# A change to a kernel

A Trainium2 kernel in raw Bass. Each change is traced through the code before it is run; then its result is given, and at the end why.

## The inputs

From the reference program:

~~~python
kernel_name = 'mk_vit_tower_cls_d2_tok_img1024_r4_108501'
~~~

The reference program's inputs, by name, type and shape:

~~~text
x: float32 [8, 1, 512, 256]
cls_tok: float32 [1, 1, 256]
L0_tok_w_qkv: float32 [768, 256]
L0_tok_b_qkv: float32 [768]
L0_tok_w_out: float32 [256, 256]
L0_tok_b_out: float32 [256]
L0_attn_W_alpha_w: float32 [256, 256]
L0_attn_W_alpha_b: float32 [256]
L0_attn_W_B_w: float32 [256, 256]
L0_attn_W_B_b: float32 [256]
L0_attn_W_C_w: float32 [256, 256]
L0_attn_W_C_b: float32 [256]
L0_attn_D_param: float32 [256]
L0_attn_ln_w: float32 [256]
L0_attn_ln_b: float32 [256]
L0_ffn_w1: float32 [1024, 256]
L0_ffn_conv_w: float32 [1024, 1, 3]
L0_ffn_conv_b: float32 [1024]
L0_ffn_w2: float32 [256, 1024]
L1_attn_W_in: float32 [1024, 256]
L1_attn_conv_w: float32 [512, 1, 4]
L1_attn_conv_b: float32 [512]
L1_attn_A_log: float32 [512, 16]
L1_attn_W_dt: float32 [512, 64]
L1_attn_b_dt: float32 [512]
L1_attn_W_B: float32 [16, 256]
L1_attn_W_C: float32 [16, 256]
L1_attn_W_out: float32 [256, 512]
L1_ffn_w_gate: float32 [1024, 256]
L1_ffn_w_up: float32 [1024, 256]
L1_ffn_w_down: float32 [256, 1024]
~~~

## The kernel

This version passes the check below. Parts that the changes do not touch are left out, as marked.

~~~python
from contextlib import ExitStack
import numpy as np
import concourse.bass as bass
from concourse import mybir
F32 = mybir.dt.float32
BF16 = mybir.dt.bfloat16
ALU = mybir.AluOpType
ACT = mybir.ActivationFunctionType
AX_X = mybir.AxisListType.X
RMAX = bass.bass_isa.ReduceOp.max
RADD = bass.bass_isa.ReduceOp.add
B, S, D = 8, 512, 256
T = S + 1
P = 128
KT = D // P
H, HD = 16, 16
HG = 4
NG = H // HG
QT = S // P
HID = 1024
HT = HID // P
DI, NS, DTR = 512, 16, 64
DT = DI // P
PAIR = 2
TURNS = B // PAIR
EPS = 1e-5
QMAX = 127.0
ROUND = 1.5 * 2.0 ** 23
SPLIT = T // 2 + 1
BANK = 512
ROWS_MAX = 6 * HD
KROWS = ROWS_MAX + 3
Q_PARTS = (0, 0, 1, 0, 1, 2)
K_PARTS = (0, 1, 0, 2, 1, 0)
VEC = {}
# ... lines 36 to 41 left out
NVEC = _n
SETUP_POOL = 6
SETUP_DVE = 5 + 5 + 2 + 15 + 1
Q_STEPS = (3, 3, 4, 5)
def plan_fills():
    order = []
    def each(*names):
        for p in range(PAIR):
            order.extend((n, p) for n in names)
    def ln(q):
        each(f"mean{q}")
        each(f"var{q}")
    for p in range(PAIR):
        order.extend((n, p) for n in ("q0", "q1", "k0", "k1", "v0", "v1"))
    for q in (0, 1):
        ln(q)
# ... lines 58 to 72 left out
FILLS = {}
for _i, _f in enumerate(plan_fills()):
    FILLS[_f] = (_i % 4, _i // 4)
NFILL = [sum(1 for s, _ in FILLS.values() if s == k) for k in range(4)]
NGRP = PAIR * NG
HEADS = PAIR * H
LAG_ST, LAG_PV = 6, 10
STEPS = HEADS + LAG_PV
O_STEP = LAG_PV + H + 2
def plan_units():
    u = []
    for s in range(STEPS):
        if s >= HG and s % HG == 0 and s <= HEADS:
            u.append(("M", s // HG - 1))
        if s < HEADS:
            u += [("S", s, t) for t in range(QT)]
        if s == O_STEP:
            u += [("O", 0, 0), ("O", 0, 1)]
    u += [("O", 1, 0), ("O", 1, 1)]
    return u
UNITS = {k: i for i, k in enumerate(plan_units())}
def build(nc, x, w, scratch, out):
    with ExitStack() as ctx:
        def sb(name, shape, dt=F32):
            return ctx.enter_context(nc.sbuf_tensor(name, shape, dt))
        sems = {}
        class Signal:
            def __init__(self, name, per):
                self.sem = ctx.enter_context(nc.semaphore(name))
                self.per, self.seen, self.name = per, 0, name
                sems[name] = self
            def by(self, ins, n=1):
                self.seen += n
                return ins.then_inc(self.sem, n)
            def wait(self, eng, k):
                assert 0 < k <= self.per, (self.name, k)
                eng.wait_ge(self.sem, k)
# ... lines 110 to 129 left out
        onorm = sb("onorm", [P, NG, S])
        osb = sb("osb", [P, S]); lsum = sb("lsum", [P, S])
        negmax = sb("negmax", [P, HG * QT]); nm_rest = sb("nm_rest", [P, HG * QT])
        nm_parts = sb("nm_parts", [P, 96], BF16)
        nm_rows = sb("nm_rows", [96, P], BF16)
        bcp = sb("bcp", [96, PAIR, T + 1], BF16)
        big = sb("big", [P, 2 * (2 * HT * T + 16)])
        mid = sb("mid", [P, PAIR * 4 * DT * T])
        probs = big[:, 0:2 * HG * QT * S].rearrange("p (b j k q) -> p b j k q", b=2, j=HG, k=QT)
        qkf = big[:, 0:PAIR * 4 * S].rearrange("p (b t q) -> p b t q", b=PAIR, t=4)
        mb = mid[:, 0:H * S].bitcast(BF16)
        q_stack = mb[:, 0:H * S].rearrange("p (h q) -> p h q", h=H)
        k_stack = mb[:, H * S:2 * H * S].rearrange("p (h q) -> p h q", h=H)
        vaug = mid[:, H * S:H * S + PAIR * QT * H * 32].rearrange("p (b k h e) -> p b k h e", b=PAIR, k=QT, h=H)
        o_ = H * S + PAIR * QT * H * 32
        parts = mid[:, o_:o_ + 3 * 2 * S].bitcast(BF16).rearrange("p (c t q) -> p c t q", c=3, t=4)
        xin = big[:, 2 * HG * QT * S - PAIR * KT * S:2 * HG * QT * S].rearrange("p (b k q) -> p b k q", b=PAIR, k=KT)
        W8 = HT * T
        def big8(p, n):
            o = p * 2 * W8 + n * W8
            return big[:, o:o + W8].rearrange("p (c t) -> p c t", c=HT)
        def big_un(p):
            o = p * 2 * W8
            return big[:, o:o + KT * T].rearrange("p (c t) -> p c t", c=KT)
        def big_sq(p):
            o = p * 2 * W8 + KT * T
            return big[:, o:o + KT * T].rearrange("p (c t) -> p c t", c=KT)
        def big4(p, n):
            o = p * 2 * W8 + 2 * KT * T + n * DT * T
            return big[:, o:o + DT * T].rearrange("p (c t) -> p c t", c=DT)
        def mid2(p, n):
            o = p * 4 * DT * T + n * KT * T
            return mid[:, o:o + KT * T].rearrange("p (c t) -> p c t", c=KT)
        def mid1(p, n):
            o = p * 4 * DT * T + n * T
            return mid[:, o:o + T]
        def mid4(p, n):
            o = p * 4 * DT * T + n * DT * T
            return mid[:, o:o + DT * T].rearrange("p (c t) -> p c t", c=DT)
        def mid_bf(p, n, c):
            o = p * 4 * DT * T + n * KT * T
            return mid[:, o:o + c * T // 2 + c % 2].bitcast(BF16)[:, 0:c * T].rearrange("p (c t) -> p c t", c=c)
        W4 = DT * T
        def st(n, i):
            o = ((0, 2, 5)[n] + i % (2, 3, 2)[n]) * W4
            return big[:, o:o + W4].rearrange("p (c t) -> p c t", c=DT)
        def c_row(i):
            o = 7 * W4 + (i % 2) * T
            return big[:, o:o + T]
        psum = ctx.enter_context(nc.psum_tensor("psum", [P, 8 * BANK], F32))
        def slot(name, p, rows=P):
            s, _ = FILLS[name, p]
            o = s * 2 * BANK + BANK - SPLIT
            return psum[0:rows, o:o + T]
        def flat_slot(name, p):
            s, _ = FILLS[name, p]
            return psum[:, s * 2 * BANK:s * 2 * BANK + BANK]
        def unit(key):
            b = UNITS[key] % 3
            return psum[:, b * BANK:(b + 1) * BANK]
        def st_unit(v):
            o = (3 + 2 * (v % 2)) * BANK
            return psum[:, o:o + 2 * BANK].rearrange("p (k q) -> p k q", k=2)
        pv_bank = psum[:, 7 * BANK:8 * BANK]
        Y0 = 254
        y_psum = psum[:, Y0:Y0 + W4]
        Y_CUTS = [0] + [k * BANK - Y0 for k in range(1, 5)] + [W4]
# ... lines 197 to 199 left out
        turn_start = ctx.enter_context(nc.semaphore("turn_start"))
        pe_done, act_done, dve_done, pool_done = (
            ctx.enter_context(nc.semaphore(f"{n}_done")) for n in ("pe", "act", "dve", "pool"))
        weights_in = ctx.enter_context(nc.semaphore("weights_in"))
        raw_in = ctx.enter_context(nc.semaphore("raw_in"))
        setup_pool = ctx.enter_context(nc.semaphore("setup_pool"))
        setup_dve = ctx.enter_context(nc.semaphore("setup_dve"))
        setup_act = ctx.enter_context(nc.semaphore("setup_act"))
# ... lines 208 to 216 left out
        stacked = [[Signal(f"stacked{p}{t}", 12 * 16) for t in range(2)] for p in range(PAIR)]
        unit_full = Signal("unit_full", len(UNITS))
        unit_free = Signal("unit_free", len(UNITS))
        nm_done = Signal("nm_done", 5 * NGRP)
        nm_stacked = Signal("nm_stacked", 3 * 16 * NGRP)
        st_full = Signal("st_full", 2 * HG * NGRP)
        probs_ready = Signal("probs_ready", 2 * HG * NGRP)
        pv_done = Signal("pv_done", NGRP)
        o_copied = Signal("o_copied", NGRP)
        l_shuffled = Signal("l_shuffled", NGRP)
        l_inverse = Signal("l_inverse", 2 * NGRP)
        o_normed = Signal("o_normed", NGRP)
        cls_ready = Signal("cls_ready", PAIR)
        ln_centered = Signal("ln_centered", n_ln)
# ... lines 231 to 279 left out
        def col(name, k=0):
            return vec[:, VEC[name] + k:VEC[name] + k + 1]
        def chunks(name_ap):
            return ((0, SPLIT), (SPLIT, T))
        def q_of(q, p):
            return q * PAIR + p + 1
        numbers = [sig.sem.num for sig in sems.values()]
        signal_range = range(min(numbers), max(numbers) + 1)
        assert not {s.num for s in (turn_start, pe_done, act_done, dve_done, pool_done, weights_in, raw_in, setup_pool, setup_dve, setup_act)} & set(signal_range)
        def q_step(q, p, n):
            return PAIR * sum(Q_STEPS[:q]) + p * Q_STEPS[q] + n
        readers = {}
        for p in range(PAIR):
            for c, name in enumerate(("q0", "q1", "k0", "k1")):
                readers[name, p] = (qk_high, 4 * p + c + 1)
            for q in range(5):
# ... lines 296 to 315 left out
        def wait_full(eng, name, p):
            s, n = FILLS[name, p]
            full[s].wait(eng, n + 1)
        block = ctx.enter_context(nc.Block())
        @block.sync
        def _(sp):
# ... lines 322 to 332 left out
            with sp.Fori(0, TURNS) as i:
                for p in range(PAIR):
                    x_in[p].by(sp.dma_start(xin[:, p], x[i * PAIR + p].rearrange("k p q -> p k q")), 16)
                def store_parts(p):
                    qk_high.wait(sp, 4 * p + 4)
                    qk_rest.wait(sp, 3 * p + 3)
                    parts_stored[p].by(sp.dma_start(scratch[p].rearrange("c t p q -> p c t q"), parts), 16)
                def stack(p, t):
                    for dst, slots, t0 in ((q_stack, Q_PARTS, 0), (k_stack, K_PARTS, 2)):
                        for n, part in enumerate(slots):
                            stacked[p][t].by(sp.dma_start(
                                dst[HD * n:HD * n + HD, 8 * t:8 * t + 8, :],
                                scratch[p, part, t0 + t].rearrange("(h d) q -> d h q", d=HD)), 16)
                def stack_max(g):
                    unit_free.wait(sp, UNITS["M", g] + 1)
                    h0 = HG * (g % NG)
                    for c in range(3):
                        nm_stacked.by(sp.dma_start(q_stack[ROWS_MAX + c:ROWS_MAX + c + 1, h0:h0 + HG, :],
                                                   nm_rows[32 * c:32 * c + HG * QT, :]), 16)
                store_parts(0)
                parts_stored[0].wait(sp, 16)
# ... lines 354 to 367 left out
                stored.wait(sp, 16 * PAIR)
                sp.nop(nofuse=True)
                sp.sem_clear(signal_range)
                sp.nop().then_inc(turn_start, 1)
        @block.tensor
        def _(pe):
            pe.wait_ge(setup_pool, SETUP_POOL)
            pe.wait_ge(setup_dve, SETUP_DVE)
            pe.wait_ge(weights_in, 16 * n_plain)
            with pe.Fori(0, TURNS) as i:
                pe.wait_ge(turn_start, i + 1)
                pe.nop(nofuse=True)
                def slot_free(name, p):
                    s, n = FILLS[name, p]
                    if n:
                        sig, k = readers[in_slot[s, n - 1]]
                        sig.wait(pe, k)
                def fill(name, p, products, rows=P):
                    slot_free(name, p)
                    o = slot(name, p, rows)
                    for a, b in ((0, SPLIT), (SPLIT, T)):
                        for n, (lhs, rhs) in enumerate(products):
                            mm = nc.tensor.matmul(o[:, a:b], lhs, rhs[:, a:b], start=(n == 0),
                                                  stop=(n == len(products) - 1))
                    full[FILLS[name, p][0]].by(mm)
                def layer_norm(q, stream):
                    for p in range(PAIR):
                        if q == 1:
                            ln_normed.wait(pe, q_of(0, p))
                        elif q == 2:
                            h1_ready.wait(pe, 2 * p + 2)
                        elif q == 3:
                            h_ready.wait(pe, 2 * p + 2)
                        elif q == 4:
                            h3_ready.wait(pe, 2 * p + 2)
                        else:
                            cls_ready.wait(pe, p + 1)
                            unit_free.wait(pe, UNITS["O", p, 1] + 1)
                        fill(f"mean{q}", p, [(mean_w[:, :], stream(p)[:, k]) for k in range(KT)])
                    for p in range(PAIR):
                        ln_squared.wait(pe, q_of(q, p))
                        sq = big_sq(p) if q == 3 else mid2(p, 2)
                        fill(f"var{q}", p, [(mean_w[:, :], sq[:, k]) for k in range(KT)])
                for p in range(PAIR):
                    x_in[p].wait(pe, 16)
                    for name, wt, c in (("q0", wq, 0), ("q1", wq, 1), ("k0", wk, 0), ("k1", wk, 1)):
                        slot_free(name, p)
                        for k in range(KT):
                            mm = nc.tensor.matmul(flat_slot(name, p), wt[:, k, c * P:(c + 1) * P], xin[:, p, k],
                                                  start=(k == 0), stop=(k == KT - 1))
                        full[FILLS[name, p][0]].by(mm)
                    for c in range(2):
                        slot_free(f"v{c}", p)
                        o = flat_slot(f"v{c}", p).rearrange("p (t e) -> p t e", t=2)
                        for t in range(2):
                            q0 = (2 * c + t) * P
                            for k in range(KT):
                                mm = nc.tensor.matmul(o[:, t], xin[:, p, k, q0:q0 + P], wv[:, k],
                                                      start=(k == 0), stop=(k == KT - 1))
                        full[FILLS[f"v{c}", p][0]].by(mm)
                qk_high.wait(pe, 4 * PAIR)
                v_ready.wait(pe, 2 * PAIR)
                pads.wait(pe, 2)
                def unit_ready(key):
                    if UNITS[key] >= 3:
                        unit_free.wait(pe, UNITS[key] - 2)
                def scores(h):
                    if h % 8 == 0:
                        stacked[h // H][h % H // 8].wait(pe, 12 * 16)
                    for t in range(QT):
                        unit_ready(("S", h, t))
                        unit_full.by(nc.tensor.matmul(unit(("S", h, t)), q_stack[0:ROWS_MAX, h % H, t * P:(t + 1) * P],
                                                      k_stack[0:ROWS_MAX, h % H, :], start=True, stop=True))
                def shifted(h):
                    if h % HG == 0:
                        nm_stacked.wait(pe, 48 * (h // HG + 1))
                    for u in range(2):
                        v = 2 * h + u
                        if v >= 2:
                            probs_ready.wait(pe, v - 1)
                        for t in range(2):
                            k0 = (2 * u + t) * P
                            mm = nc.tensor.matmul(st_unit(v)[:, t], k_stack[0:KROWS, h % H, k0:k0 + P],
                                                  q_stack[0:KROWS, h % H, :], start=True, stop=True)
                        st_full.by(mm)
                def values(g, t):
                    if t == 0:
                        probs_ready.wait(pe, 2 * HG * (g + 1))
                        if g:
                            o_copied.wait(pe, g)
                    for j in range(HG):
                        mm = nc.tensor.matmul(pv_bank[32 * j:32 * j + 32, :], vaug[:, g // NG, t, HG * (g % NG) + j],
                                              probs[:, g % 2, j, t], start=(t == 0), stop=(t == QT - 1))
                    if t == QT - 1:
                        pv_done.by(mm)
                def project(p):
                    o_normed.wait(pe, NG * (p + 1))
                    for c in range(KT):
                        unit_ready(("O", p, c))
                        for g in range(NG):
                            mm = nc.tensor.matmul(unit(("O", p, c)), wo[:, g, c * P:(c + 1) * P], onorm[:, g],
                                                  start=(g == 0), stop=(g == NG - 1))
                        unit_full.by(mm)
                for s in range(STEPS):
                    if s >= HG and s % HG == 0 and s <= HEADS:
                        g = s // HG - 1
                        unit_ready(("M", g))
                        nm_done.wait(pe, 5 * (g + 1))
                        unit_full.by(nc.tensor.transpose(unit(("M", g))[0:96, 0:P // 2].bitcast(BF16), nm_parts[:, :],
                                                         identb[:, :]))
                    if s < HEADS:
                        scores(s)
                    if 0 <= s - LAG_ST < HEADS:
                        shifted(s - LAG_ST)
                    if s >= LAG_PV:
                        values((s - LAG_PV) // HG, (s - LAG_PV) % HG)
                    if s == O_STEP:
                        project(0)
                project(1)
                unit_free.wait(pe, len(UNITS))
                probs_ready.wait(pe, 2 * HG * NGRP)
                o_copied.wait(pe, NGRP)
                layer_norm(0, lambda p: hres[:, p])
                layer_norm(1, lambda p: mid2(p, 0))
                for p in range(PAIR):
                    affine.wait(pe, 2 * p + 2)
                    for name, wt in (("a", wa), ("u", wB)):
                        for c in range(KT):
                            fill(f"{name}{c}", p, [(wt[:, k, c * P:(c + 1) * P], mid2(p, 1)[:, k]) for k in range(KT)])
                for p in range(PAIR):
                    l0_scanned.wait(pe, p + 1)
                    for c in range(KT):
                        fill(f"c{c}", p, [(wC[:, k, c * P:(c + 1) * P], mid2(p, 5)[:, k]) for k in range(KT)])
                layer_norm(2, lambda p: hres[:, p])
                for p in range(PAIR):
                    q_ready.wait(pe, q_of(0, p))
                    for c in range(HT):
                        fill(f"f{c}", p, [(w1[:, k, c * P:(c + 1) * P], mid_bf(p, 1, 2)[:, k]) for k in range(KT)])
                for p in range(PAIR):
                    q_ready.wait(pe, q_of(1, p))
                    for c in range(KT):
                        fill(f"g{c}", p, [(w2[:, k, c * P:(c + 1) * P], mid_bf(p, 5, HT)[:, k]) for k in range(HT)])
                layer_norm(3, lambda p: hres[:, p])
                for p in range(PAIR):
                    ln_normed.wait(pe, q_of(3, p))
                    for c in range(DT):
                        fill(f"x{c}", p, [(wx[:, k, c * P:(c + 1) * P], big_un(p)[:, k]) for k in range(KT)])
                for p in range(PAIR):
                    for c in range(DT):
                        fill(f"z{c}", p, [(wz[:, k, c * P:(c + 1) * P], big_un(p)[:, k]) for k in range(KT)])
                for p in range(PAIR):
                    fill("bc", p, [(wbc[:, k], big_un(p)[:, k]) for k in range(KT)], rows=96)
                for p in range(PAIR):
                    for c in range(DT):
                        fill(f"d{c}", p, [(wdt[:, c * P:(c + 1) * P], big_un(p)[0:DTR, 0])])
                sp_pre.wait(pe, DT * PAIR)
                bc_split.wait(pe, 6 * PAIR)
                def spread_row(k, r, o0, a, b):
                    return nc.tensor.matmul(psum[:, o0:o0 + b - a], sel[:, r:r + 1].broadcast_to([96, P]),
                                            bcp[:, k // NS, a:b], start=True, stop=True)
                def spread_b(k):
                    if k:
                        b_used.wait(pe, k)
                    for a, b in ((0, SPLIT), (SPLIT, T)):
                        mm = spread_row(k, k % NS, B0 + a, a, b)
                    b_spread.by(mm)
                def spread_c(k, part):
                    if k or part:
                        c_copied.wait(pe, 2 * k + part)
                    a, b = ((0, SPLIT), (SPLIT, T))[part]
                    c_spread.by(spread_row(k, NS + k % NS, 7 * BANK, a, b))
                for k in range(2):
# ... lines 540 to 544 left out
                for k in range(PAIR * NS):
# ... lines 546 to 548 left out
                    hc_ready.wait(pe, k + 1)
                    if n == 0 and k:
                        gated.wait(pe, k // NS)
                    flat = st(2, k).rearrange("p c t -> p (c t)")
                    for m, (a, b) in enumerate(zip(Y_CUTS, Y_CUTS[1:])):
                        mm = nc.tensor.matmul(y_psum[:, a:b], ident[:, :], flat[:, a:b],
                                              start=(n == 0), stop=(n == NS - 1))
                        if m == 1 and k + 2 < PAIR * NS:
                            spread_c(k + 2, 1)
                        if m == 2 and k + 4 < PAIR * NS:
                            spread_b(k + 4)
                    y_summed.by(mm)
                gated.wait(pe, PAIR)
                c_copied.wait(pe, 2 * NS * PAIR)
                b_used.wait(pe, NS * PAIR)
                for p in range(PAIR):
                    for c in range(KT):
                        fill(f"w{c}", p, [(wout[:, k, c * P:(c + 1) * P], mid4(p, 0)[:, k]) for k in range(DT)])
                layer_norm(4, lambda p: hres[:, p])
                for p in range(PAIR):
                    q_ready.wait(pe, q_of(2, p))
                    for c in range(HT):
                        for name, wt in (("G", wg), ("U", wu)):
                            fill(f"{name}{c}", p, [(wt[:, k, c * P:(c + 1) * P], mid_bf(p, 1, 2)[:, k]) for k in range(KT)])
                for p in range(PAIR):
                    q_ready.wait(pe, q_of(3, p))
                    for c in range(KT):
                        fill(f"y{c}", p, [(wd[:, k, c * P:(c + 1) * P], mid_bf(p, 5, HT)[:, k]) for k in range(HT)])
                for s in range(4):
                    full[s].wait(pe, NFILL[s])
                pe.drain().then_inc(pe_done, 1)
        @block.scalar
        def _(act):
            def run(o, a, func, **kw):
                return nc.scalar.activation(o, a, func, **kw)
            act.wait_ge(weights_in, 16 * n_plain)
            act.wait_ge(setup_dve, 1)
            run(aneg[:, :], vec[:, VEC["alog"]:VEC["alog"] + DT * NS], ACT.Exp).then_inc(setup_act, 1)
            act.wait_ge(setup_dve, SETUP_DVE)
            with act.Fori(0, TURNS) as i:
                act.wait_ge(turn_start, i + 1)
                act.nop(nofuse=True)
                def layer_norm(q):
                    for p in range(PAIR):
                        ln_centered.wait(act, q_of(q, p))
                        xc = big_un(p) if q == 3 else mid2(p, 1 if q == 1 else 0)
                        sq = big_sq(p) if q == 3 else mid2(p, 2)
                        ln_squared.by(run(sq, xc, ACT.Square))
                    for p in range(PAIR):
                        wait_full(act, f"var{q}", p)
                        ln_rstd.by(run(mid1(p, 14), slot(f"var{q}", p), ACT.Ln, bias=eps[:, 0:1]))
                    for p in range(PAIR):
                        ln_rstd.wait(act, 2 * PAIR * q + p + 1)
                        ln_rstd.by(run(mid1(p, 14), mid1(p, 14), ACT.Exp, scale=-0.5))
                for p in range(PAIR):
                    for c, name in enumerate(("q0", "q1", "k0", "k1")):
                        bias = col("bq" if c < 2 else "bk", c % 2)
                        wait_full(act, name, p)
                        qk_f32.by(run(qkf[:, p, c], flat_slot(name, p), ACT.Identity, bias=bias))
                        if c == 0 and p:
                            parts_stored[p - 1].wait(act, 16)
                        qk_high.by(run(parts[:, 0, c], flat_slot(name, p), ACT.Identity, bias=bias))
                qk_rest.wait(act, 3 * PAIR)
                full[FILLS["v1", PAIR - 1][0]].wait(act, FILLS["v1", PAIR - 1][1] + 1)
                for s in range(LAG_ST, STEPS + 2):
                    h = s - LAG_ST
                    if h < HEADS:
                        for u in range(2):
                            v = 2 * h + u
                            st_full.wait(act, v + 1)
                            if h >= 2 * HG and h % HG == 0 and u == 0:
                                pv_done.wait(act, h // HG - 1)
                            probs_ready.by(run(probs[:, h // HG % 2, h % HG, 2 * u:2 * u + 2], st_unit(v), ACT.Exp,
                                               scale=HD ** -0.5))
                    r, k = divmod(s - LAG_PV - HG, HG)
                    if r >= 0 and k == 0:
                        pv_done.wait(act, r + 1)
                        if r:
                            o_normed.wait(act, r)
                        o_copied.by(run(osb[:, :], pv_bank, ACT.Copy))
                    if r >= 0 and k == 1:
                        l_shuffled.wait(act, r + 1)
                        l_inverse.by(run(lsum[:, :], lsum[:, :], ACT.Ln))
                        l_inverse.wait(act, 2 * r + 1)
                        l_inverse.by(run(lsum[:, :], lsum[:, :], ACT.Exp, scale=-1.0))
                layer_norm(0)
                layer_norm(1)
                for p in range(PAIR):
                    ln_normed.wait(act, q_of(1, p))
                    for c in range(KT):
                        affine.by(run(mid2(p, 1)[:, c], mid2(p, 1)[:, c], ACT.Identity, bias=col("lnb", c),
                                      scale=col("lnw", c)))
                pads.wait(act, 4)
                for p in range(PAIR):
                    for c in range(KT):
                        wait_full(act, f"a{c}", p)
                        alpha_ready.by(run(mid2(p, 3)[:, c, 1:T], slot(f"a{c}", p)[:, 1:T], ACT.Sigmoid, bias=col("ba", c)))
                    for c in range(KT):
                        wait_full(act, f"u{c}", p)
                        u_ready.by(run(mid2(p, 4)[:, c], slot(f"u{c}", p), ACT.Identity, bias=col("bB", c)))
                layer_norm(2)
                for p in range(PAIR):
                    for c in range(HT + 2):
                        if c < HT:
                            f_deq.wait(act, HT * p + c + 1)
                            f_mid.by(run(big8(p, 1)[:, c], big8(p, 0)[:, c], ACT.Identity, bias=col("cb", c),
                                         scale=col("cw", 3 * c + 1)))
                        if c >= 2:
                            f_tap.wait(act, 2 * (HT * p + c - 2) + 2)
                            f_silu.by(run(big8(p, 1)[:, c - 2], big8(p, 1)[:, c - 2], ACT.Silu))
                layer_norm(3)
                for p in range(PAIR):
                    for c in range(DT):
                        wait_full(act, f"x{c}", p)
                        m_tap0.by(run(mid4(p, 0)[:, c], slot(f"x{c}", p), ACT.Identity, bias=col("mb", c),
                                      scale=col("mw", 4 * c + 3)))
                for p in range(PAIR):
                    for c in range(DT):
                        wait_full(act, f"z{c}", p)
                        z_silu.by(run(mid4(p, 1)[:, c], slot(f"z{c}", p), ACT.Silu))
                for p in range(PAIR):
                    for c in range(DT):
                        m_tap.wait(act, 3 * (DT * p + c) + 3)
                        m_silu.by(run(mid4(p, 0)[:, c], mid4(p, 0)[:, c], ACT.Silu))
                for p in range(PAIR):
                    for c in range(DT):
                        wait_full(act, f"d{c}", p)
                        sp_pre.by(run(mid4(p, 2)[:, c], slot(f"d{c}", p), ACT.Identity, bias=col("bdt", c)))
                for p in range(PAIR):
                    sp_pre.wait(act, DT * (p + 1))
                    sp_act.by(run(mid4(p, 3), mid4(p, 2), ACT.Abs))
                for p in range(PAIR):
                    sp_act.wait(act, p + 1)
                    sp_act.by(run(mid4(p, 3), mid4(p, 3), ACT.Exp, scale=-1.0))
                for p in range(PAIR):
                    sp_act.wait(act, PAIR + p + 1)
                    sp_act.by(run(big4(p, 0), mid4(p, 3), ACT.Ln, bias=1.0))
                dt_ready.wait(act, PAIR)
                bc_split.wait(act, 6 * PAIR)
                pads.wait(act, 6)
                for p in range(PAIR):
                    for n in range(NS):
# ... lines 691 to 693 left out
                        for c in range(DT):
                            decay.by(run(st(0, k)[:, c, 1:T], mid4(p, 2)[:, c, 1:T], ACT.Exp,
                                         scale=aneg[:, c * NS + n:c * NS + n + 1]))
                        if k >= 2:
                            hc_ready.wait(act, k - 1)
                        for part, (a, b) in enumerate(((0, SPLIT), (SPLIT, T))):
                            c_spread.wait(act, 2 * k + part + 1)
                            c_copied.by(run(c_row(k)[:, a:b], c_psum[:, 0:b - a], ACT.Copy))
                layer_norm(4)
                for p in range(PAIR):
                    for c in range(HT):
                        g_deq.wait(act, HT * p + c + 1)
                        g_silu.by(run(big8(p, 0)[:, c], big8(p, 0)[:, c], ACT.Silu))
                g_silu.wait(act, HT * PAIR)
                act.drain().then_inc(act_done, 1)
        @block.vector
        def _(dve):
            V = nc.vector
            def affine2(o, a, s1, s2, op0, op1=ALU.bypass):
                return V.tensor_scalar(o, a, s1, s2, op0, op1)
            def over_channels(row, tiles=KT):
                return row.unsqueeze(1).broadcast_to([P, tiles, T])
# ... lines 716 to 726 left out
            for n, raw in enumerate(raws):
                V.tensor_reduce(wsum[:, n:n + 1], raw, AX_X, ALU.add, apply_absolute_value=True).then_inc(setup_dve, 1)
                done += 1
            dve.wait_ge(setup_pool, SETUP_POOL + 1)
# ... lines 731 to 752 left out
            with dve.Fori(0, TURNS) as i:
                dve.wait_ge(turn_start, i + 1)
                dve.nop(nofuse=True)
                def layer_norm(q, stream):
                    xc = [big_un(p) if q == 3 else mid2(p, 1 if q == 1 else 0) for p in range(PAIR)]
                    for p in range(PAIR):
                        wait_full(dve, f"mean{q}", p)
                        ln_centered.by(V.tensor_tensor(xc[p], stream(p), over_channels(slot(f"mean{q}", p)), ALU.subtract))
                    for p in range(PAIR):
                        ln_rstd.wait(dve, 2 * PAIR * q + PAIR + p + 1)
                        ln_normed.by(V.tensor_tensor(xc[p], xc[p], over_channels(mid1(p, 14)), ALU.mult))
                def absmax(q, p, a):
                    absmax_part.by(V.tensor_reduce(mid1(p, 6), a.rearrange("p c t -> p t c"), AX_X, ALU.max,
                                                   apply_absolute_value=True))
                def quantise(q, p, a, y, o, tiles):
                    absmax_all.wait(dve, q_of(q, p))
                    m, step, inv = mid1(p, 15), mid1(p, 7), mid1(p, 8)
                    n = 0
                    def next_step(ins):
                        nonlocal n
                        q_scale.by(ins)
                        n += 1
                        q_scale.wait(dve, q_step(q, p, n))
# ... lines 776 to 791 left out
                def add_ffn(f, name):
                    for p in range(PAIR):
                        for c in range(KT):
                            wait_full(dve, f"{name}{c}", p)
                            res_scaled.by(V.tensor_tensor(mid2(p, 2)[:, c], slot(f"{name}{c}", p), mid1(p, 9), ALU.mult))
                        for c in range(KT):
                            res_scaled.wait(dve, 2 * PAIR * f + 2 * p + c + 1)
                            h_ready.by(V.tensor_tensor(hres[:, p, c], hres[:, p, c], mid2(p, 2)[:, c], ALU.add))
                for p in range(PAIR):
                    cls_ready.by(V.tensor_copy(hres[:, p, :, 0], vec[:, VEC["cls"]:VEC["cls"] + 2]))
                for p in range(PAIR):
                    qk_f32.wait(dve, 4 * p + 4)
                    qk_high.wait(dve, 4 * p + 4)
                    qk_rest.by(V.tensor_tensor(qkf[:, p], qkf[:, p], parts[:, 0], ALU.subtract))
                    qk_rest.wait(dve, 3 * p + 1)
                    qk_rest.by(V.tensor_copy(parts[:, 1], qkf[:, p]))
                    qk_rest.wait(dve, 3 * p + 2)
                    qk_rest.by(V.tensor_tensor(parts[:, 2], qkf[:, p], parts[:, 1], ALU.subtract))
                    for c in range(2):
                        wait_full(dve, f"v{c}", p)
                        v_ready.by(V.tensor_tensor(
                            vaug[:, p, 2 * c:2 * c + 2, :, 0:HD],
                            flat_slot(f"v{c}", p).rearrange("p (t h e) -> p t h e", t=2, h=H),
                            bv[:, :].rearrange("p (h e) -> p h e", h=H).unsqueeze(1).broadcast_to([P, 2, H, HD]), ALU.add))
                def take_max(h):
                    for t in range(QT):
                        unit_full.wait(dve, UNITS["S", h, t] + 1)
                        k = h % HG * QT + t
                        if k == 0 and h:
                            nm_done.wait(dve, 5 * (h // HG))
                        unit_free.by(V.tensor_reduce(negmax[:, k:k + 1], unit(("S", h, t)), AX_X, ALU.max, negate=True))
                def split_max(g):
                    unit_free.wait(dve, UNITS["S", HG * g + HG - 1, QT - 1] + 1)
                    w_ = HG * QT
                    hi, mi, lo = (nm_parts[:, 32 * c:32 * c + w_] for c in range(3))
                    if g:
                        unit_full.wait(dve, UNITS["M", g - 1] + 1)
                    nm_done.by(V.tensor_copy(hi, negmax[:, :]))
                    nm_done.wait(dve, 5 * g + 1)
                    nm_done.by(V.tensor_tensor(nm_rest[:, :], negmax[:, :], hi, ALU.subtract))
                    nm_done.wait(dve, 5 * g + 2)
                    nm_done.by(V.tensor_copy(mi, nm_rest[:, :]))
                    nm_done.wait(dve, 5 * g + 3)
                    nm_done.by(V.tensor_tensor(nm_rest[:, :], nm_rest[:, :], mi, ALU.subtract))
                    nm_done.wait(dve, 5 * g + 4)
                    nm_done.by(V.tensor_copy(lo, nm_rest[:, :]))
                for s in range(STEPS + 2):
                    if s >= HG and s % HG == 0 and s <= HEADS:
                        g = s // HG - 1
                        unit_full.wait(dve, UNITS["M", g] + 1)
                        if g:
                            nm_stacked.wait(dve, 48 * g)
                        unit_free.by(V.tensor_copy(nm_rows[:, :], unit(("M", g))[0:96, 0:P // 2].bitcast(BF16)))
                    if s < HEADS:
                        take_max(s)
                        if s % HG == HG - 1:
                            split_max(s // HG)
                    r, k = divmod(s - LAG_PV - HG, HG)
                    if r >= 0 and k == 0:
                        o_copied.wait(dve, r + 1)
                        l_shuffled.by(V.stream_shuffle(lsum[:, :], osb[:, :], mask=[16 + k % 16 for k in range(32)]))
                    if s in (O_STEP, STEPS + 1):
                        p = 0 if s == O_STEP else 1
                        for c in range(KT):
                            unit_full.wait(dve, UNITS["O", p, c] + 1)
                            unit_free.by(affine2(hres[:, p, c, 1:T], unit(("O", p, c)), col("bo", c), None, ALU.add))
                layer_norm(0, lambda p: hres[:, p])
                layer_norm(1, lambda p: mid2(p, 0))
                for p in range(PAIR):
                    alpha_ready.wait(dve, 2 * p + 2)
                    u_ready.wait(dve, 2 * p + 2)
                    l0_scanned.by(V.tensor_tensor_scan(
                        mid2(p, 5).rearrange("p c t -> p (c t)"), mid2(p, 3).rearrange("p c t -> p (c t)"),
                        mid2(p, 4).rearrange("p c t -> p (c t)"), 0.0, ALU.mult, ALU.add))
                for p in range(PAIR):
                    for c in range(KT):
                        wait_full(dve, f"c{c}", p)
                        h1_part.by(V.scalar_tensor_tensor(out=hres[:, p, c], in0=slot(f"c{c}", p), scalar=col("bC", c),
                                                          in1=hres[:, p, c], op0=ALU.add, op1=ALU.add))
                    for c in range(KT):
                        h1_part.wait(dve, 2 * p + c + 1)
                        h1_ready.by(V.scalar_tensor_tensor(out=hres[:, p, c], in0=mid2(p, 0)[:, c], scalar=col("Dp", c),
                                                           in1=hres[:, p, c], op0=ALU.mult, op1=ALU.add))
                layer_norm(2, lambda p: hres[:, p])
                for p in range(PAIR):
                    ln_normed.wait(dve, q_of(2, p))
                    absmax(0, p, mid2(p, 0))
                for p in range(PAIR):
                    quantise(0, p, mid2(p, 0), mid2(p, 2), mid_bf(p, 1, 2), KT)
                for p in range(PAIR):
                    hd, acc = big8(p, 0), big8(p, 1)
                    def scale_back(c):
                        wait_full(dve, f"f{c}", p)
                        f_deq.by(V.tensor_tensor(hd[:, c], slot(f"f{c}", p), mid1(p, 9), ALU.mult))
                    scale_back(0)
                    scale_back(1)
                    for c in range(HT):
                        k = HT * p + c
                        f_mid.wait(dve, k + 1)
                        f_tap.by(V.scalar_tensor_tensor(out=acc[:, c, 1:T], in0=hd[:, c, 0:T - 1], scalar=col("cw", 3 * c),
                                                        in1=acc[:, c, 1:T], op0=ALU.mult, op1=ALU.add))
                        if c + 2 < HT:
                            scale_back(c + 2)
                        f_tap.wait(dve, 2 * k + 1)
                        f_tap.by(V.scalar_tensor_tensor(out=acc[:, c, 0:T - 1], in0=hd[:, c, 1:T], scalar=col("cw", 3 * c + 2),
                                                        in1=acc[:, c, 0:T - 1], op0=ALU.mult, op1=ALU.add))
                    if p:
                        f_silu.wait(dve, HT * p)
                        absmax(1, p - 1, big8(p - 1, 1))
                f_silu.wait(dve, HT * PAIR)
                absmax(1, PAIR - 1, big8(PAIR - 1, 1))
                for p in range(PAIR):
                    quantise(1, p, big8(p, 1), big8(p, 0), mid_bf(p, 5, HT), HT)
                add_ffn(0, "g")
# ... lines 906 to 944 left out
                def spread(k):
                    b_spread.wait(dve, k + 1)
                    if k >= 3:
                        hc_ready.wait(dve, k - 2)
                    b_used.by(V.tensor_tensor(st(1, k), mid4(k // NS, 3), over_channels(b_psum, DT), ALU.mult))
                def gate(p):
                    y_summed.wait(dve, NS * (p + 1))
                    gated.by(V.tensor_tensor(mid4(p, 0), y_psum.rearrange("p (c t) -> p c t", c=DT), mid4(p, 1),
                                             ALU.mult))
                dtx_ready.wait(dve, PAIR)
                spread(0)
                for k in range(PAIR * NS):
                    if k + 1 < PAIR * NS:
                        spread(k + 1)
                    if k % NS == 1 and k > NS:
                        gate(k // NS - 1)
                    decay.wait(dve, DT * (k + 1))
# ... lines 962 to 993 left out
        def _(pool):
            G = nc.gpsimd
# ... lines 996 to 1007 left out
            with pool.Fori(0, TURNS) as i:
                pool.wait_ge(turn_start, i + 1)
                pool.nop(nofuse=True)
                def reduce_absmax(q):
                    for p in range(PAIR):
                        absmax_part.wait(pool, q_of(q, p))
                        absmax_all.by(G.partition_all_reduce(mid1(p, 15), mid1(p, 6), P, RMAX))
                pads.by(G.memset(k_stack[ROWS_MAX:KROWS, :, :], 1.0))
                pads.wait(pool, 1)
                pads.by(G.memset(vaug[:, :, :, :, HD:32].rearrange("p b k h e -> p (b k h) e"), 1.0))
                for g in range(NGRP):
                    l_inverse.wait(pool, 2 * g + 2)
                    if g == NG:
                        unit_full.wait(pool, UNITS["O", 0, 1] + 1)
                    o_normed.by(G.tensor_tensor(onorm[:, g % NG], osb[:, :], lsum[:, :], ALU.mult))
                for p in range(PAIR):
                    if p == 0:
                        pv_done.wait(pool, NGRP)
                    pads.by(G.memset(mid2(p, 3)[:, :, 0:1], 0.0))
                reduce_absmax(0)
# ... lines 1028 to 1046 left out
                pool.drain().then_inc(pool_done, 1)
        for sig in sems.values():
            assert sig.seen == sig.per, (sig.name, sig.seen, sig.per)
_WEIGHTS = ["w1", "w2", "wg", "wu", "wd", "wq", "wk", "wv", "wo", "wa", "wB", "wC", "wx", "wz", "wbc", "wout", "wdt",
            "vec", "bv"]
def kernel(**inputs):
# ... lines 1053 to 1089 left out
    x = nc.dram_tensor("in_x", (B, KT, P, S), F32, kind="ExternalInput").ap()
    w = {}
    for name in _WEIGHTS:
        arrays[f"in_{name}"] = _np.ascontiguousarray(ws[name])
        w[name] = nc.dram_tensor(f"in_{name}", ws[name].shape, F32, kind="ExternalInput").ap()
    scratch = nc.dram_tensor("scratch", (PAIR, 3, 4, P, S), BF16, kind="Internal").ap()
    out = nc.dram_tensor("out_0", (B, KT, P, T), F32, kind="ExternalOutput").ap()
# ... lines 1097 to 1101 left out
~~~

## The check

Each version is built for the chip and then run in the instruction-level simulator with its race detector on. The run must end, and the outputs must be finite and agree with the reference within bounds. A version can fail by a data race, a semaphore race, a deadlock, NaN or inf, wrong values, a read of memory that it has not written, or a refusal by the build. The simulator fills memory that was never written with NaN and refuses most reads of bytes that still belong to an earlier tile.

## Change 1, to the kernel above

~~~diff
--- before.py
+++ after.py
@@ -431,24 +431,21 @@
                 def unit_ready(key):
                     if UNITS[key] >= 3:
                         unit_free.wait(pe, UNITS[key] - 2)
-                def scores(h):
-                    if h % 8 == 0:
+                def scores(h, t):
+                    if h % 8 == 0 and t == 0:
                         stacked[h // H][h % H // 8].wait(pe, 12 * 16)
-                    for t in range(QT):
-                        unit_ready(("S", h, t))
-                        unit_full.by(nc.tensor.matmul(unit(("S", h, t)), q_stack[0:ROWS_MAX, h % H, t * P:(t + 1) * P],
-                                                      k_stack[0:ROWS_MAX, h % H, :], start=True, stop=True))
-                def shifted(h):
-                    if h % HG == 0:
+                    unit_ready(("S", h, t))
+                    unit_full.by(nc.tensor.matmul(unit(("S", h, t)), q_stack[0:ROWS_MAX, h % H, t * P:(t + 1) * P],
+                                                  k_stack[0:ROWS_MAX, h % H, :], start=True, stop=True))
+                def shifted(h, t):
+                    v = 2 * h + t // 2
+                    if h % HG == 0 and t == 0:
                         nm_stacked.wait(pe, 48 * (h // HG + 1))
-                    for u in range(2):
-                        v = 2 * h + u
-                        if v >= 2:
-                            probs_ready.wait(pe, v - 1)
-                        for t in range(2):
-                            k0 = (2 * u + t) * P
-                            mm = nc.tensor.matmul(st_unit(v)[:, t], k_stack[0:KROWS, h % H, k0:k0 + P],
-                                                  q_stack[0:KROWS, h % H, :], start=True, stop=True)
+                    if t % 2 == 0 and v >= 2:
+                        probs_ready.wait(pe, v - 1)
+                    mm = nc.tensor.matmul(st_unit(v)[:, t % 2], k_stack[0:KROWS, h % H, t * P:(t + 1) * P],
+                                          q_stack[0:KROWS, h % H, :], start=True, stop=True)
+                    if t % 2:
                         st_full.by(mm)
                 def values(g, t):
                     if t == 0:
@@ -475,12 +472,13 @@
                         nm_done.wait(pe, 5 * (g + 1))
                         unit_full.by(nc.tensor.transpose(unit(("M", g))[0:96, 0:P // 2].bitcast(BF16), nm_parts[:, :],
                                                          identb[:, :]))
-                    if s < HEADS:
-                        scores(s)
-                    if 0 <= s - LAG_ST < HEADS:
-                        shifted(s - LAG_ST)
-                    if s >= LAG_PV:
-                        values((s - LAG_PV) // HG, (s - LAG_PV) % HG)
+                    for t in range(QT):
+                        if s < HEADS:
+                            scores(s, t)
+                        if 0 <= s - LAG_ST < HEADS:
+                            shifted(s - LAG_ST, t)
+                        if s >= LAG_PV and t == 1:
+                            values((s - LAG_PV) // HG, (s - LAG_PV) % HG)
                     if s == O_STEP:
                         project(0)
                 project(1)
~~~

### Trace

1. The diff, in order.
- Hunk 1, `scores(h, t)`: one query tile per call. It touches `unit` banks 0-2, `unit_full`, `unit_free` and `stacked`.
- Hunk 1, `shifted(h, t)`: one key tile per call, with `v = 2 * h + t // 2`. It touches `st_unit` banks 3-6, `nm_stacked`, `probs_ready` and `st_full`.
- Hunk 2, the step loop: for t in 0..3 it runs scores, then shifted, and at `t == 1` runs `values`. `values` itself is unchanged (bank 7, `probs_ready`, `o_copied`, `pv_done`).

2. Constants. H=16 and PAIR=2 give HEADS=32. HG=4 gives NGRP=8. `LAG_ST, LAG_PV = 6, 10` gives STEPS=42, and O_STEP=28. The inner index t shadows nothing that is read later.

3. Do the slices in `shifted` stay the same? The old code had `k0 = (2 * u + t) * P`. The new t runs 0..3 with slice `t * P` and bank half `t % 2`. For h=0: t=0 gives v=0 half 0, t=1 gives v=0 half 1 and the increment, t=2 gives v=1 half 0, t=3 gives v=1 half 1 and the increment. Products and count match the old ones: two `st_full` increments per head, 64 in all against `2 * HG * NGRP` = 64. For the last head, h=31, v ends at 63.

4. Do PSUM banks conflict under interleaving? `unit` uses `b = UNITS[key] % 3`, so banks 0-2. `st_unit` starts at bank 3 or 5 and covers two banks, each written by one start/stop matmul of 512 columns. `pv_bank` is bank 7. These are disjoint, so a `start=True` in one cannot clear the written bits of another's bank; on trn2 the Trainium skill's PSUM page limits that clear to the 2 KiB bank of the output. The accumulation in bank 7 over t=0..3 still has only its own matmuls between first and last.

5. Is `st_unit` reused before ScalarE has read it? The wait is `if t % 2 == 0 and v >= 2: probs_ready.wait(pe, v - 1)`. At h=1, t=0, v=2, it waits for 1, meaning v=0 was read. At h=1, t=2, v=3, it waits for 2, meaning v=1 was read. Both halves of a unit follow that wait in the tensor queue, so the reuse is covered. Each wait concerns unit v-2, which belongs to the previous head, so it never needs the rest of the current head.

6. Does `unit_full` still count in unit order? `plan_units` lists M first, then the four S units of a step, then O. The new loop issues M, then S with t=0..3, and project only after the t loop. Matmuls complete in program order, so the counts match the indices.

7. `scores` waits on `unit_free` for `UNITS[key] - 2`. VectorE's `take_max(s)` frees each unit after its own `unit_full`, and needs nothing from `shifted` of the same step. At s=4, VectorE waits for `UNITS["M", 0] + 1`, issued by the tensor queue at the top of s=4. No cycle arises there.

8. `nm_stacked` is now awaited after one scores tile rather than four. At s=6, h=0, it waits for 48. `stack_max(0)` depends on M0, freed by VectorE at its step 4. At s=10, h=4, it waits for 96, from M1 at step 8. The producers sit two steps earlier. The SP lines that order `stack` and `stack_max` are partly left out, so their own waits cannot be checked here.

9. `values` has moved ahead of half of `shifted`. Which of its waits could need the later half? First `probs_ready.wait(pe, 2 * HG * (g + 1))`. At s=10, g=0, it needs 8, that is v=0..7, heads 0-3. Head 3 was shifted at s=9. ScalarE at its own step 9 applies Exp to v=6 and 7, with no `pv_done` wait since `h >= 2 * HG` is false. This wait is met. At g=0 the `o_copied` wait is skipped by `if g:`.

10. Steps 11, 12 and 13 call `values(0, 1)`, `(0, 2)` and `(0, 3)`. None has a wait, and the last does `pv_done.by(mm)`, making it 1. By the end of step 13, heads 0-7 have been shifted and `st_full` reaches 16. ScalarE can bring `probs_ready` to 16 at its step 13.

11. Step 14 on the tensor queue: `scores(14, 0)`, then `shifted(8, 0)` with v=16, where `probs_ready.wait(pe, 15)` is met. Then `scores(14, 1)`, then `shifted(8, 1)`, which raises `st_full` to 17. Next `values(1, 0)`: `probs_ready` must reach 16, which holds, and then `o_copied.wait(pe, g)` with g=1. Behind this wait stand `shifted(8, 2)` and `shifted(8, 3)`, the call that would raise `st_full` to 18.

12. Who raises `o_copied` to 1? Only ScalarE does, through `o_copied.by(run(osb[:, :], pv_bank, ACT.Copy))`. With `r, k = divmod(s - LAG_PV - HG, HG)`, r=0 and k=0 come at ScalarE's step s=14. In that iteration the h part stands first: h=8, u=0, v=16, `st_full.wait(act, 17)` is met, `pv_done.wait(act, 1)` is met, and Exp runs. Then u=1, v=17, `st_full.wait(act, 18)`. Only after that does the o_copied block follow.

13. Does the cycle close on every schedule? ScalarE stands at `st_full` >= 18 with the value 17, while the tensor queue stands at `o_copied` >= 1 with the value 0. Each increment lies behind the other's wait. ScalarE's queue is strict FIFO, and the tensor queue's only reordering is a pull-ahead of weight loads, so neither can pass its wait. No other engine increments either semaphore: VectorE only waits on `o_copied`. The old order issued `shifted(8)` whole, taking `st_full` to 18, before `values(1, 0)`, which broke the circle.

14. Remaining places, briefly. The same crossing would recur at s=18, 22 and so on, but is never reached. `project(0)` still follows the whole t loop, and the final waits are unchanged. The `.by` totals all match, so the build's `seen == per` assertion has no reason to fire. Operands keep legal shapes: 96 or 99 partitions from 0, and 512 moving columns.

15. Weighing. No bank conflict, count error or stale read was found before s=14 of the first turn. The mutual wait of step 13 depends on no timing and comes in that first turn. The forecast is that the run stops with TensorE on `o_copied` and ScalarE on `st_full`: a deadlock.

Verdict before the run: it deadlocks (chance of passing: 2 in 100).

### Result

The version deadlocked.

~~~text
DeadlockException: Deadlock detected!
simulate(): machine quiescent with 63 timeline(s) still parked — deadlock:
  core 0 I-150: parked on SemWait { wait: SyncWait { sync_type: semaphore, id: 128, ant_name: Some("unit_free"), wait_mode: sem_ge_imm, wait_value: Some(68), wait_reg: None }, receive_overhead_ns: 0 }
  core 0 I-2139: parked on SemWait { wait: SyncWait { sync_type: semaphore, id: 131, ant_name: Some("st_full"), wait_mode: sem_ge_imm, wait_value: Some(18), wait_reg: None }, receive_overhead_ns: 8 }
  core 0 I-3105: parked on SemWait { wait: SyncWait { sync_type: semaphore, id: 127, ant_name: Some("unit_full"), wait_mode: sem_ge_imm, wait_value: Some(62), wait_reg: None }, receive_overhead_ns: 7 }
[cut]
~~~

## Trying a fix

Steps 11 to 13 found this fault. I-2139, parked on st_full >= 18, fits ScalarE at v=17; I-3105, on unit_full >= 62, fits VectorE before S(14, 2); the printed unit_free >= 68 fits `stack_max(3)`. TensorE's o_copied line is likely in the cut. Only `values(g, 0)` must follow `shifted(h, 3)`.

~~~diff
--- before.py
+++ after.py
@@ -478,5 +478,5 @@
                         if 0 <= s - LAG_ST < HEADS:
                             shifted(s - LAG_ST, t)
-                        if s >= LAG_PV and t == 1:
+                        if s >= LAG_PV and t == (1 if (s - LAG_PV) % HG else QT - 1):
                             values((s - LAG_PV) // HG, (s - LAG_PV) % HG)
                     if s == O_STEP:
~~~

At s=14, 18 and every later group start, `values(g, 0)` now follows `shifted(h, 3)`, so st_full reaches the count ScalarE needs before its copy raises o_copied. The other `values` calls have no wait and stay at t == 1. Each call still runs once per step, so the counts hold. The remaining risk is a left-out SP wait that the scores and shifted interleaving might upset; printed waits of later steps show no second cycle. Chance of passing: 93 in 100.

The patched version passed the check.

The pass confirms that removing the cycle lets the run end with no second fault; the patched version was not run on a chip. It cures the fault. Given up is only the earlier place of `values(g, 0)`. "Only `values(g, 0)` must follow" fails at g=0, where `if g:` skips the wait. "every later group start" fails at s=38, where `shifted` no longer runs. ScalarE's copy, moved ahead of the second `st_full` wait, is by the printed code another place to mend.

## Why change 1 failed

The deciding rule comes from the code: each increment follows the other queue's wait. The Trainium skill's PSUM page gives strict FIFO for ScalarE and in-order matmuls, so a chip would hang too. In the first kernel, whole `shifted(8)` preceded `values(1, 0)` and protected it.

The trace in hindsight. The forecast was right, and by the real cause. Steps 11 to 13 decided it, and they hold. Step 8 left the SP order open because lines are left out. The failing run stalled at step 14, after the first `nm_stacked` waits, and did not test those later in the turn; the patched version passed them with the same interleave of `scores` and `shifted`.

To carry over. When a per-tile interleave moves a call with a wait ahead of part of another call, check whether the engine that must satisfy that wait first needs the increment now left behind it, and walk both queues at the first step where the wait is active.
